# A change to a kernel

A Trainium2 kernel in raw Bass. Each change is traced through the code before it is run; then its result is given, and at the end why.

## The inputs

From the reference program:

~~~python
kernel_name = 'mk_decoder_postln_d1_seqx_r8_5469e0'
~~~

The reference program's inputs, by name, type and shape:

~~~text
x: float32 [16, 64, 512]
ctx_4096: float32 [16, 64, 512]
L0_attn_Wq: float32 [512, 512]
L0_attn_Wk: float32 [512, 128]
L0_attn_Wv: float32 [512, 128]
L0_attn_Wo: float32 [512, 512]
L0_xattn_Wq: float32 [512, 64]
L0_xattn_Wkv: float32 [1024, 64]
L0_xattn_Wout: float32 [64, 512]
L0_xattn_b_out: float32 [64]
L0_xattn_g: float32 [1, 64, 1]
L0_ffn_gate_w: float32 [16, 512]
L0_ffn_bias: float32 [16]
L0_ffn_Wg: float32 [16, 256, 512]
L0_ffn_Wu: float32 [16, 256, 512]
L0_ffn_Wd: float32 [16, 512, 256]
L0_ffn_Sg: float32 [256, 512]
L0_ffn_Su: float32 [256, 512]
L0_ffn_Sd: float32 [512, 256]
~~~

## The kernel

This version passes the check below. Parts that the changes do not touch are left out, as marked.

~~~python
from contextlib import ExitStack
import concourse.bass as bass
import concourse.mybir as mybir
import numpy as np
F32, F16, BF16, U32 = mybir.dt.float32, mybir.dt.float16, mybir.dt.bfloat16, mybir.dt.uint32
ALU = mybir.AluOpType
ACT = mybir.ActivationFunctionType
AX = mybir.AxisListType
B, S, H = 16, 64, 512
PAIRS = B // 2
HC = H // 128
NHQ, NHKV, D = 32, 8, 16
REP = NHQ // NHKV
NKV = NHKV * D
XH, XD = 8, 64
E, TOPK, I = 16, 4, 256
EPS = 1e-5
WS = 64.0
NEG = -1e30
# ... lines 20 to 24 left out
def due(count):
    return not isinstance(count, int) or count > 0
def decoder_layer(nc, d):
    ctx = ExitStack()
    with ctx:
        def sb(name, shape, dt=F32):
            return ctx.enter_context(nc.sbuf_tensor(name, shape, dt))
        pairs_stack = ExitStack()
        def sb_pairs(name, shape, dt=F32):
            return pairs_stack.enter_context(nc.sbuf_tensor(name, shape, dt))
        def sem(name):
            return ctx.enter_context(nc.semaphore(name))
        ident = sb("ident", [128, 128])
        eps = sb("eps", [128, 1])
        gbias = sb("gbias", [128, E])
# ... lines 40 to 44 left out
        before = sb("before", [128, E, E])
        rope = sb_pairs("rope", [128, 2, 16])
        kmask = sb_pairs("kmask", [128, NHKV])
        mask_q = sb_pairs("mask_q", [128, 128], BF16)
        mask_k = sb_pairs("mask_k", [128, NHKV, S], BF16)
        onesbd = sb_pairs("onesbd", [128, 128])
        wqkv_h = sb_pairs("wqkv_h", [128, HC, 768], F16)
        wqkv_l = sb_pairs("wqkv_l", [128, HC, 768], F16)
        wo = sb_pairs("wo", [128, REP, H])
        xwq_h = sb_pairs("xwq_h", [128, H], F16)
        xwq_l = sb_pairs("xwq_l", [128, H], F16)
        xwk_h = sb_pairs("xwk_h", [128, H], F16)
        xwk_l = sb_pairs("xwk_l", [128, H], F16)
        wv_in = sb_pairs("wv_in", [XD, XH, XD])
        wout_in = sb_pairs("wout_in", [XD, XH, XD])
        pbd = sb_pairs("pbd", [128, XH, 2, XD])
        pmean = sb_pairs("pmean", [128, XH])
        xvec = sb_pairs("xvec", [128, 2 + XD])
        bmean = sb_pairs("bmean", [128, 1])
        bc = sb_pairs("bc", [128, 1])
        pause = sb_pairs("pause", [128, 1])
        gw_in = sb_pairs("gw_in", [128, HC, E])
        gw_h = sb_pairs("gw_h", [128, HC, E], F16)
        gw_l = sb_pairs("gw_l", [128, HC, E], F16)
# ... lines 69 to 105 left out
        mask_q_in = prob[:].rearrange("p b g m -> p (b g m)")[:, 0:128]
        mask_k_in = prob[:, 1, 0:NHKV, :]
        zero = sb_pairs("zero", [128, H])
        w_in = k_t[:].rearrange("p b t c -> p (b t c)")[:, 0:HC * 768].rearrange("p (c n) -> p c n", c=HC)
        xw_in = x_q[:].rearrange("p b t c -> p (b t c)")[:, 0:2 * H].rearrange("p (c n) -> p c n", c=2)
# ... lines 111 to 123 left out
        pf = ctx.enter_context(nc.psum_tensor("pf", [128, 512], F32))
        pk = ctx.enter_context(nc.psum_tensor("pk", [128, 1024], F32))
        px = ctx.enter_context(nc.psum_tensor("px", [128, 1024], F32))
# ... lines 127 to 133 stand in the diff
        s_qkt, s_qts, s_kbd, s_sc = (sem(n) for n in ("s_qkt", "s_qts", "s_kbd", "s_sc"))
        s_amax, s_asub, s_aexp, s_asum, s_arec = (sem(n) for n in ("s_amax", "s_asub", "s_aexp", "s_asum", "s_arec"))
        s_anorm, s_pt, s_pts, s_pv, s_ot, s_wo = (sem(n) for n in ("s_anorm", "s_pt", "s_pts", "s_pv", "s_ot", "s_wo"))
        s_ln1, s_rs1 = sem("s_ln1"), sem("s_rs1")
        s_ch, s_cl, s_x1h, s_x1l = (sem(n) for n in ("s_ch", "s_cl", "s_x1h", "s_x1l"))
        s_kmm, s_kmax, s_kneg, s_kexp, s_ktr, s_kts = (sem(n) for n in ("s_kmm", "s_kmax", "s_kneg", "s_kexp", "s_ktr", "s_kts"))
        s_kx, s_kxs, s_m, s_krec, s_mts = (sem(n) for n in ("s_kx", "s_kxs", "s_m", "s_krec", "s_mts"))
        s_qmm, s_qmax, s_qsub, s_qexp, s_qsum, s_qrec = (sem(n) for n in ("s_qmm", "s_qmax", "s_qsub", "s_qexp", "s_qsum", "s_qrec"))
        s_qnorm, s_qtr, s_xq = (sem(n) for n in ("s_qnorm", "s_qtr", "s_xq"))
        s_fin, s_oc, s_osq, s_var, s_vln, s_rst = (sem(n) for n in ("s_fin", "s_oc", "s_osq", "s_var", "s_vln", "s_rst"))
        s_ln2, s_rs2, s_x2st, s_x2t, s_xfh, s_xfl, s_gate, s_score = (
            sem(n) for n in ("s_ln2", "s_rs2", "s_x2st", "s_x2t", "s_xfh", "s_xfl", "s_gate", "s_score"))
        s_y2 = sem("s_y2")
        s_zero, s_ldsh, s_x2w = sem("s_zero"), sem("s_ldsh"), sem("s_x2w")
        s_out = [sem(f"s_out{i}") for i in range(4)]
# ... lines 149 to 176 stand in the diff
                def load_xt(j):
                    if due(j):
                        sp.wait_ge(s_xl, j)
                    sp.dma_start(xt_st[:], d["xt"][bass.ds(j, 1)].rearrange("o p c t -> (o p) c t")).then_inc(s_ld_xt, 16)
                def load_x(j):
                    if due(4 * j - 3):
                        sp.wait_ge(s_ln1, 4 * j - 3)
                    sp.dma_start(x_st[:], d["x"][bass.ds(j, 1)].rearrange("o p h -> (o p) h")).then_inc(s_ld_x, 16)
                def load_c(j):
                    if due(2 * j):
                        sp.wait_ge(s_cl, 2 * j)
                    sp.dma_start(ctx_st[:], d["ctx"][bass.ds(j, 1)].rearrange("o p h -> (o p) h")).then_inc(s_ld_c, 16)
                def load_ct(j):
# ... lines 190 to 227 stand in the diff
                store_x2(PAIRS - 1)
                sp.wait_ge(s_zero, 16)
            @block.tensor
            def _(pe):
                def qkv(j):
                    pe.wait_ge(s_xh, j + 1)
                    pe.wait_ge(s_xl, j + 1)
# ... lines 235 to 238 left out
                    parts = [(xt_h, wqkv_h), (xt_h, wqkv_l), (xt_l, wqkv_h)]
                    for lo, n in ((0, 512), (512, 256)):
                        for i, (x, w) in enumerate(parts):
                            for c in range(HC):
# ... lines 243 to 245 left out
                def turn_qk(j):
# ... lines 247 to 253 left out
                def scores(j, b):
# ... lines 255 to 265 left out
                PT_BANK = [1024, 0, 512, 1024]
                def turn_prob(j, t):
# ... lines 268 to 273 left out
                    for g in range(2):
                        gp = 2 * half + g
                        for rp in range(2):
                            lo = PT_BANK[t] + 256 * g + 128 * rp
                            mm = pe.transpose(pa[:, lo:lo + 128],
# ... lines 279 to 281 left out
                def weigh_values(j):
# ... lines 283 to 289 left out
                def out_proj(j):
                    pe.wait_ge(s_ot, j + 1)
                    for r in range(REP):
# ... lines 293 to 307 stand in the diff
                        pe.wait_ge(s_cl, 2 * j + b + 1)
                    if due(8 * j + u):
                        pe.wait_ge(s_kexp, 8 * j + u)
                    pe.matmul(pk[:, 0:512], xwk_h[:, 128 * dt:128 * dt + 128], cs[:, b, :], start=True, stop=False)
                    pe.matmul(pk[:, 0:512], xwk_l[:, 128 * dt:128 * dt + 128], cs[:, b, :], start=False,
                              stop=True).then_inc(s_kmm, 1)
                def k_turn(j, u):
                    pe.wait_ge(s_kexp, 8 * j + u + 1)
                    if due(8 * j + u):
                        pe.wait_ge(s_kts, 8 * j + u)
                    for t in range(4):
                        mm = pe.transpose(pk[:, 512 + 128 * t:640 + 128 * t], k_e[:, u % 2, 128 * t:128 * t + 128], ident[:])
                    mm.then_inc(s_ktr, 1)
                def k_contract(j):
# ... lines 322 to 328 stand in the diff
                                           start=(t == 0), stop=(t == 3))
# ... lines 330 to 335 stand in the diff
                                       pbd[:, h].rearrange("p b o -> p (b o)"), start=True, stop=True)
                    mm.then_inc(s_m, 1)
                def q_product(j, u):
                    b, nt = u // 4, u % 4
                    if nt == 0:
                        pe.wait_ge(s_x1l, 2 * j + b + 1)
                    if due(8 * j + u):
                        pe.wait_ge(s_qsub, 8 * j + u)
                    pe.matmul(px[:, 0:512], xs[:, b, 128 * nt:128 * nt + 128], xwq_h[:], start=True, stop=False)
                    pe.matmul(px[:, 0:512], xs[:, b, 128 * nt:128 * nt + 128], xwq_l[:], start=False,
                              stop=True).then_inc(s_qmm, 1)
                def q_turn(j, u):
                    pe.wait_ge(s_qnorm, 8 * j + u + 1)
                    if due(8 * j + u):
                        pe.wait_ge(s_xq, 8 * j + u)
# ... lines 351 to 358 stand in the diff
                            mm = pe.matmul(pf[64 * b:64 * b + 64, :], m_t[:, t, b, :], x_q[:, b, t, :],
                                           start=(t == 0), stop=(t == 3))
                    mm.then_inc(s_fin, 1)
                def variance(j):
                    pe.wait_ge(s_osq, j + 1)
                    pe.matmul(pf[:], onesbd[:], osq[:], start=True, stop=True).then_inc(s_var, 1)
                def turn_x2(j):
                    pe.wait_ge(s_ln2, 4 * j + 4)
                    pe.wait_ge(s_vln, j + 1)
                    for c in range(HC):
                        mm = pe.transpose(pf[:, 128 * c:128 * c + 128], x2_st[:, 128 * c:128 * c + 128], ident[:])
                    mm.then_inc(s_x2t, 1)
                def gate(j):
                    pe.wait_ge(s_xfl, j + 1)
                    pe.wait_ge(s_xfh, j + 1)
                    parts = [(xf_h, gw_h), (xf_h, gw_l), (xf_l, gw_h), (xf_l, gw_l)]
                    for i, (x, w) in enumerate(parts):
                        for c in range(HC):
# ... lines 377 to 404 stand in the diff
                                turn_qk(j + 1)
                            if u == 3:
                                scores(j + 1, 0)
                            if u == 4:
                                scores(j + 1, 1)
                            if u == 5:
                                turn_prob(j + 1, 0)
                                turn_prob(j + 1, 1)
                            if u == 6:
                                turn_prob(j + 1, 2)
                                turn_prob(j + 1, 3)
                            if u == 7:
                                weigh_values(j + 1)
                        if prev:
                            if u == 6:
# ... lines 420 to 426 stand in the diff
                    for b in range(2):
                        mm = pe.matmul(pf[64 * b:64 * b + 64, 64 * h:64 * h + 64], wv_in[:, h, :], wout_in[:, h, :],
# ... lines 429 to 437 stand in the diff
                    act.wait_ge(s_ld_xt, 16 * (j + 1))
                    if due(j):
                        act.wait_ge(s_qkv, j)
                    act.activation(xt_h[:], xt_st[:], ACT.Copy).then_inc(s_xh, 1)
                def values(j):
# ... lines 443 to 445 left out
                    for b in range(2):
                        for g in range(2):
                            act.activation(vbd[64 * g:64 * g + 64, b, :, g, :],
                                           pa[64 * b:64 * b + 64, 640:768].rearrange("p (a g d) -> p a g d", a=4, g=2)[:, :, g, :],
                                           ACT.Copy, scale=1 / WS).then_inc(s_vbd, 1)
                def q_out(j):
                    act.wait_ge(s_qkt, j + 1)
                    if due(2 * j):
                        act.wait_ge(s_sc, 2 * j)
                    act.activation(q_t[:].rearrange("p b r q -> p r b q"),
                                   pa[:, 1024:1536].rearrange("p (r b q) -> p r b q", r=REP, b=2), ACT.Copy).then_inc(s_qts, 1)
                def a_exp(j, b):
                    act.wait_ge(s_asub, 2 * j + b + 1)
                    act.activation(prob[:, b], prob[:, b], ACT.Exp, scale=D ** -0.5).then_inc(s_aexp, 1)
                PT_BANK = [1024, 0, 512, 1024]
                def prob_out(j, t):
# ... lines 462 to 468 left out
                def o_out(j):
                    act.wait_ge(s_pv, j + 1)
                    if due(j):
                        act.wait_ge(s_wo, j)
                    act.activation(o_t[:].rearrange("p r b q -> p b r q"),
                                   pa[:, 0:512].rearrange("p (b r q) -> p b r q", r=REP, b=2), ACT.Copy).then_inc(s_ot, 1)
                def root1(j):
                    act.wait_ge(s_ln1, 4 * j + 3)
                    act.activation(ln1[:], mv1[:, 1:2], ACT.Ln, bias=eps[:]).then_inc(s_rs1, 1)
                    act.wait_ge(s_rs1, 2 * j + 1)
                    act.activation(rstd1[:], ln1[:], ACT.Exp, scale=-0.5).then_inc(s_rs1, 1)
                def split_c(j, b):
                    act.wait_ge(s_ld_c, 16 * (j + 1))
                    if due(8 * j - 4 + 4 * b):
                        act.wait_ge(s_kmm, 8 * j - 4 + 4 * b)
                    act.activation(cs[64 * b:64 * b + 64, b, :], ctx_st[64 * b:64 * b + 64, :], ACT.Copy).then_inc(s_ch, 1)
                def split_x1(j, b):
                    act.wait_ge(s_ln1, 4 * j + 4)
                    if due(8 * j - 4 + 4 * b):
                        act.wait_ge(s_qmm, 8 * j - 4 + 4 * b)
                    act.activation(xs[64 * b:64 * b + 64, b, :],
                                   xres[64 * b:64 * b + 64, bass.ds(j, 1), :].rearrange("p o h -> p (o h)"),
                                   ACT.Copy).then_inc(s_x1h, 1)
                def k_exp(j, u):
# ... lines 493 to 509 left out
                def kx_out(j):
                    act.wait_ge(s_kx, j + 1)
                    if due(j):
                        act.wait_ge(s_m, j)
                    act.activation(kx[:], pf[:], ACT.Copy).then_inc(s_kxs, 1)
# ... lines 515 to 532 left out
                def root_o(j):
                    act.wait_ge(s_var, j + 1)
                    act.activation(ort[:], pf[:], ACT.Ln, bias=eps[:]).then_inc(s_vln, 1)
                    act.wait_ge(s_vln, j + 1)
                    act.activation(ort[:], ort[:], ACT.Exp, scale=-0.5).then_inc(s_rst, 1)
                def root2(j):
# ... lines 539 to 541 left out
                    act.activation(rstd2[:], ln2[:], ACT.Exp, scale=-0.5).then_inc(s_rs2, 1)
                def x2t_hi(j):
                    act.wait_ge(s_x2t, j + 1)
                    act.activation(xf_h[:, bass.ds(j, 1)].rearrange("p o c t -> p (o c t)"), pf[:], ACT.Copy).then_inc(s_xfh, 1)
                def score_out(j):
# ... lines 547 to 593 stand in the diff
                            if u == 5:
                                root2(j - 1)
                            if u == 6:
# ... lines 597 to 603 stand in the diff
                                q_out(j + 1)
                            if u in (3, 4):
                                a_exp(j + 1, u - 3)
# ... lines 607 to 625 stand in the diff
                    dve.wait_ge(s_qkv, j + 1)
                    if due(j):
# ... lines 628 to 630 left out
                    dve.tensor_tensor(qk_cos[:].rearrange("p a b c -> p a (b c)"), qk.rearrange("p a b c -> p a (b c)"),
                                      rope[:, 0, :].unsqueeze(1).to_broadcast([128, n, 16]), ALU.mult).then_inc(s_rope, 1)
                    for half in range(2):
                        dve.tensor_tensor(qk_sin[:, :, half, :], qk[:, :, 1 - half, :],
                                          rope[:, 1, 8 * half:8 * half + 8].unsqueeze(1).to_broadcast([128, n, 8]),
                                          ALU.mult).then_inc(s_rope, 1)
                    dve.wait_ge(s_rope, 4 * j + 3)
                    dve.tensor_tensor(qk_cos[:], qk_cos[:], qk_sin[:], ALU.add).then_inc(s_rope, 1)
                def key_blocks(j):
                    dve.wait_ge(s_qkt, j + 1)
                    if due(2 * j):
                        dve.wait_ge(s_sc, 2 * j)
                    dve.tensor_tensor(kbd[:],
                                      pa[:, 768:896].rearrange("p (b m) -> p b m", b=2).unsqueeze(2).to_broadcast([128, 2, NHKV, S]),
                                      kmask[:].unsqueeze(1).unsqueeze(3).to_broadcast([128, 2, NHKV, S]), ALU.mult).then_inc(s_kbd, 1)
                def a_softmax(j, b):
# ... lines 647 to 654 left out
                def a_total(j, b):
# ... lines 656 to 661 left out
                def norm1_stats(j):
# ... lines 663 to 670 left out
                def norm1(j):
                    dve.wait_ge(s_rs1, 2 * j + 2)
                    dve.tensor_scalar(xres[:, bass.ds(j, 1), :].rearrange("p o h -> p (o h)"), y1[:], mv1[:, 0:1], rstd1[:],
                                      ALU.subtract, ALU.mult).then_inc(s_ln1, 1)
                def k_max(j, u):
                    dve.wait_ge(s_kmm, 8 * j + u + 1)
                    if due(8 * j - 7 + u):
                        dve.wait_ge(s_kexp, 8 * j - 7 + u)
                    dve.tensor_reduce(kmx[:, u:u + 1], pk[:, 0:512], AX.X, ALU.min).then_inc(s_kmax, 1)
# ... lines 680 to 696 left out
                def k_sums(j):
                    dve.wait_ge(s_kexp, 8 * j + 8)
                    if due(j):
                        dve.wait_ge(s_mts, j)
                    dve.reciprocal(krec[:], ksum[:]).then_inc(s_krec, 1)
                def m_out(j):
# ... lines 703 to 710 left out
                def norm2_stats(j):
                    dve.wait_ge(s_rst, j + 1)
                    dve.scalar_tensor_tensor(y2[:], oc[:], xvec[:, 1:2], ort[:], ALU.mult, ALU.mult).then_inc(s_ln2, 1)
                    dve.wait_ge(s_ln2, 4 * j + 1)
                    dve.tensor_tensor(y2[:], y2[:], xres[:, bass.ds(j, 1), :].rearrange("p o h -> p (o h)"),
                                      ALU.add).then_inc(s_y2, 1)
# ... lines 717 to 721 left out
                def norm2(j):
# ... lines 723 to 725 left out
                    dve.tensor_scalar(x2_st[:], y2[:], mv2[:, 0:1], rstd2[:], ALU.subtract, ALU.mult).then_inc(s_ln2, 1)
                def x2t_lo(j):
# ... lines 728 to 766 stand in the diff
                                key_blocks(j + 1)
                            if u == 3:
                                a_softmax(j + 1, 0)
                            if u == 4:
                                a_total(j + 1, 0)
                                a_softmax(j + 1, 1)
                            if u == 5:
                                a_total(j + 1, 1)
                        if prev and u == 5:
                            norm2_stats(j - 1)
                dve.memset(vbd[:], 0.0).then_inc(s_setv, 1)
# ... lines 778 to 804 stand in the diff
                    pool.wait_ge(s_arec, 2 * j + b + 1)
                    pool.tensor_tensor(prob[:, b], prob[:, b], arec[:, b, :].unsqueeze(2).to_broadcast([128, 16, S]),
                                       ALU.mult).then_inc(s_anorm, 1)
                def q_norm(j, u):
                    pool.wait_ge(s_qrec, 8 * j + u + 1)
                    q = q_e[:, u % 2, :].rearrange("p (h d) -> p h d", d=XD)
                    pool.tensor_tensor(q, q, qrec[:, u, :].unsqueeze(2).to_broadcast([128, XH, XD]),
                                       ALU.mult).then_inc(s_qnorm, 1)
# ... lines 813 to 816 left out
                def split_x(j):
                    pool.wait_ge(s_ld_xt, 16 * (j + 1))
                    pool.wait_ge(s_xh, j + 1)
                    if due(j):
                        pool.wait_ge(s_qkv, j)
                    pool.tensor_tensor(xt_l[:], xt_st[:], xt_h[:], ALU.subtract).then_inc(s_xl, 1)
                def split_c(j, b):
                    pool.wait_ge(s_ch, 2 * j + b + 1)
                    if due(8 * j - 4 + 4 * b):
                        pool.wait_ge(s_kmm, 8 * j - 4 + 4 * b)
                    pool.tensor_tensor(cs[64 - 64 * b:128 - 64 * b, b, :], ctx_st[64 * b:64 * b + 64, :],
                                       cs[64 * b:64 * b + 64, b, :], ALU.subtract).then_inc(s_cl, 1)
                def split_x1(j, b):
                    pool.wait_ge(s_x1h, 2 * j + b + 1)
                    if due(8 * j - 4 + 4 * b):
                        pool.wait_ge(s_qmm, 8 * j - 4 + 4 * b)
# ... lines 833 to 884 stand in the diff
        sg = sb("sg", [128, 2, I])
        z = sb("z", [128, 2, I])
# ... lines 887 to 895 left out
        SLOT, GUC = WEXP // 6, 4 * I * HC // 2
# ... lines 897 to 949 left out
        PIECES = [(0, 512), (512, GUC)]
# ... lines 951 to 953 left out
        with nc.Block() as block:
# ... lines 955 to 970 left out
            def _(pe):
# ... lines 972 to 1026 left out
                def project(q):
                    own = (q - 2) % 4 // 2
# ... lines 1029 to 1087 left out
            def _(act):
# ... lines 1089 to 1111 left out
                def split_gu(s, piece):
                    lo, hi = PIECES[piece]
# ... lines 1114 to 1116 left out
                def split_x(q):
                    act.activation(xg_h[:, q % 2].rearrange("p c t -> p (c t)"), pa[:, XT[q % 2]], ACT.Copy).then_inc(s_gxh, 1)
# ... lines 1119 to 1174 left out
                with act.Fori(1, n - 1) as p:
# ... lines 1176 to 1183 left out
                act.wait_ge(s_sty[0], 32 * n - 16)
                out(1)
                act.wait_ge(s_y, 4 * n)
# ... lines 1187 to 1192 stand in the diff
                    act.wait_ge(s_rs3, 2 * i + 1)
                    act.activation(rstd3[:, i, :], ln3[:, i, :], ACT.Exp, scale=-0.5).then_inc(s_rs3, 1)
            @block.vector
            def _(dve):
# ... lines 1197 to 1301 left out
                def split_gu(s, piece):
                    lo, hi = PIECES[piece]
                    dve.scalar_tensor_tensor(w_l[:, s, lo:hi], gu_raw[:, s, lo:hi], WS, w_h[:, s, lo:hi],
                                             ALU.mult, ALU.subtract).then_inc(s_gul, 1)
                def split_x(q):
                    dve.tensor_tensor(xg_l[:, q % 2].rearrange("p c t -> p (c t)"), pa[:, XT[q % 2]],
                                      xg_h[:, q % 2].rearrange("p c t -> p (c t)"), ALU.subtract).then_inc(s_gxl, 1)
# ... lines 1309 to 1373 left out
            def _(pool):
                def load_x(t, q, count):
                    pool.tensor_copy(at_x[:, q:q + 1], ids[:, bass.ds(t, 1)]).then_inc(s_stage, 1)
                    pool.wait_ge(s_stage, count + 1)
                    pool.sem_inc(s_passed, 1)
                    pool.indirect_dma_start(xg[:, q], None, x2_rows, bass.IndirectOffsetOnAxis(ap=at_x[:, q:q + 1], axis=0)).then_inc(s_ldx[q], 16)
# ... lines 1380 to 1440 left out
def layouts(i):
# ... lines 1442 to 1445 left out
    wo = i["L0_attn_Wo"].reshape(NHKV, REP, D, H).transpose(1, 0, 2, 3).reshape(REP, 128, H)
    wqkv = np.concatenate([wq, i["L0_attn_Wk"], i["L0_attn_Wv"]], 1)
# ... lines 1448 to 1455 left out
    mask_k = np.where(q[None, :] > q[:, None], np.float32(NEG), np.float32(0))[:, None, :].repeat(NHKV, 1)
    mask_q = np.tile(np.eye(S, dtype=np.float32), (1, 2))
    mask_q, mask_k = (np.concatenate([m, np.zeros_like(m)], 0) for m in (mask_q, mask_k))
# ... lines 1459 to 1492 left out
~~~

## The check

Each version is built for the chip and then run in the instruction-level simulator with its race detector on. The run must end, and the outputs must be finite and agree with the reference within bounds. A version can fail by a data race, a semaphore race, a deadlock, NaN or inf, wrong values, a read of memory that it has not written, or a refusal by the build. The simulator fills memory that was never written with NaN and refuses most reads of bytes that still belong to an earlier tile.

## Change 1, to the kernel above

~~~diff
--- before.py
+++ after.py
@@ -127,7 +127,7 @@
         pgu = pk[:].rearrange("p (i c) -> p i c", i=2)
         py = px[:].rearrange("p (i c) -> p i c", i=2)
         pzt = pf[:, 0:256]
-        s_const, s_wraw = sem("s_const"), sem("s_wraw")
+        s_const, s_wraw, s_wqkv, s_wh, s_wl = (sem(n) for n in ("s_const", "s_wraw", "s_wqkv", "s_wh", "s_wl"))
         s_setv, s_setp, s_seta = sem("s_setv"), sem("s_setp"), sem("s_seta")
         s_ld_xt, s_ld_x, s_ld_c, s_ld_ct = (sem(n) for n in ("s_ld_xt", "s_ld_x", "s_ld_c", "s_ld_ct"))
         s_xh, s_xl, s_qkv, s_rope, s_vbd = (sem(n) for n in ("s_xh", "s_xl", "s_qkv", "s_rope", "s_vbd"))
@@ -149,28 +149,29 @@
         s_route, s_gu, s_sg, s_z, s_zt, s_zh, s_zl, s_y, s_acc = (
             sem(n) for n in ("s_route", "s_gu", "s_sg", "s_z", "s_zt", "s_zh", "s_zl", "s_y", "s_acc"))
         s_stat3, s_rs3, s_norm3 = sem("s_stat3"), sem("s_rs3"), sem("s_norm3")
-        SETA, SETV = 5, 16
-        def walk(eng, attention, iteration):
-            attention(0)
-            iteration(0, True, True, False)
-            iteration(1, True, True, True)
-            with eng.Fori(2, PAIRS - 1) as j:
-                iteration(j, True, True, True)
-            iteration(PAIRS - 1, False, True, True)
-            iteration(PAIRS, False, False, True)
+        SETA, SETV = 3, 15
+        def walk(eng, iteration):
+            iteration(-1, True, True, False, False)
+            iteration(0, True, True, True, False)
+            iteration(1, True, True, True, True)
+            with eng.Fori(2, PAIRS - 2) as j:
+                iteration(j, True, True, True, True)
+            iteration(PAIRS - 2, True, False, True, True)
+            iteration(PAIRS - 1, False, False, True, True)
+            iteration(PAIRS, False, False, False, True)
         def q_tile(j, u, lag):
             v = u - 2 - lag
             return (j, v) if v >= 0 else (j - 1, v + 8)
-        def q_runs(j, u, lag, keys, prev):
-            return keys if u - 2 - lag >= 0 else prev
+        def q_runs(u, lag, own, prev):
+            return own if u - 2 - lag >= 0 else prev
         def k_tile(j, u):
-            return (j, u - 1) if u >= 1 else (j - 1, 7)
-        def k_runs(u, keys, prev):
-            return keys if u >= 1 else prev
+            return (j + 1, u - 1) if u >= 1 else (j, 7)
+        def k_runs(u, ahead, own):
+            return ahead if u >= 1 else own
         CONSTS = [("ident", ident), ("rope", rope), ("kmask", kmask), ("mask_q", mask_q_in), ("mask_k", mask_k_in),
                   ("onesbd", onesbd)]
-        RAW = [("wqkv", w_in), ("wo", wo), ("xw", xw_in), ("wv", wv_in), ("wout", wout_in), ("xvec", xvec),
-               ("gw", gw_in), ("gbias", gbias), ("before", before)]
+        RAW = [("xw", xw_in), ("wv", wv_in), ("wout", wout_in), ("xvec", xvec),
+               ("gw", gw_in), ("wo", wo), ("gbias", gbias), ("before", before)]
         with nc.Block() as block:
             @block.sync
             def _(sp):
@@ -190,38 +191,35 @@
                     if due(j):
                         sp.wait_ge(s_kx, j)
                     sp.dma_start(ctxt_st[:], d["ctxt"][bass.ds(j, 1)].rearrange("o p c t -> (o p) c t")).then_inc(s_ld_ct, 16)
-                def iteration(j, last):
-                    if last < 2:
+                def iteration(j, ahead, more):
+                    if more:
                         load_xt(j + 2)
-                    load_ct(j)
-                    if last < 3:
+                    if ahead:
+                        load_ct(j + 1)
                         load_x(j + 1)
-                        load_c(j + 1)
+                    if more:
+                        load_c(j + 2)
                 def store_x2(j):
                     sp.wait_ge(s_x2st, j + 1)
                     if due(16 * j):
                         sp.wait_ge(s_x2w, 16 * j)
                     sp.dma_start(x2_rows[bass.ds(128 * j, 128)], xres[:, bass.ds(j, 1), :].rearrange("p o h -> p (o h)")).then_inc(s_x2w, 16)
-                for name, tile in RAW[:1]:
-                    sp.dma_start(tile[:], d[name]).then_inc(s_wraw, 16)
+                sp.dma_start(w_in[:], d["wqkv"]).then_inc(s_wqkv, 16)
                 load_xt(0)
+                load_c(0)
                 for name, tile in CONSTS:
                     sp.dma_start(tile[:], d[name]).then_inc(s_const, 16)
-                for name, tile in RAW[1:]:
+                for name, tile in RAW:
                     sp.dma_start(tile[:], d[name]).then_inc(s_wraw, 16)
-                load_c(0)
-                load_x(0)
-                load_xt(1)
-                iteration(0, 1)
-                iteration(1, 1)
+                for j in range(-1, 2):
+                    iteration(j, True, True)
                 with sp.Fori(2, PAIRS - 2) as j:
-                    iteration(j, 1)
+                    iteration(j, True, True)
                     store_x2(j - 2)
                 sp.dma_start(y_rows[128 * TILES // 2:].rearrange("(t p) h -> p t h", p=128),
                              zero[:].unsqueeze(1).to_broadcast([128, TILES // 2, H])).then_inc(s_zero, 16)
-                iteration(PAIRS - 2, 2)
+                iteration(PAIRS - 2, True, False)
                 store_x2(PAIRS - 4)
-                iteration(PAIRS - 1, 3)
                 store_x2(PAIRS - 3)
                 sp.dma_start(sh_raw, d["wsh"]).then_inc(s_ldsh, 16)
                 store_x2(PAIRS - 2)
@@ -293,15 +291,13 @@
                         mm = pe.matmul(pa[:, 512:1024], o_t[:, r].rearrange("p b q -> p (b q)"), wo[:, r, :],
                                        start=(r == 0), stop=(r == REP - 1))
                     mm.then_inc(s_wo, 1)
-                def attention(j):
-                    qkv(j)
-                    turn_qk(j)
-                    scores(j, 0)
-                    scores(j, 1)
-                    for t in range(4):
-                        turn_prob(j, t)
-                    weigh_values(j)
-                    out_proj(j)
+                def setup():
+                    pe.wait_ge(s_wraw, 16 * len(RAW))
+                    for h in range(XH):
+                        for b in range(2):
+                            mm = pe.matmul(pf[64 * b:64 * b + 64, 64 * h:64 * h + 64], wv_in[:, h, :], wout_in[:, h, :],
+                                           start=True, stop=True)
+                    mm.then_inc(s_setp, 1)
                 def k_product(j, u):
                     b, dt = u // 4, u % 4
                     if dt == 0:
@@ -322,7 +318,7 @@
                     pe.wait_ge(s_kts, 8 * j + 8)
                     pe.wait_ge(s_ld_ct, 16 * (j + 1))
                     if due(j):
-                        pe.wait_ge(s_score, j)
+                        pe.wait_ge(s_mts, j)
                     for t in range(4):
                         for b in range(2):
                             mm = pe.matmul(pf[64 * b:64 * b + 64, :], ctxt_st[:, t, 64 * b:64 * b + 64], k_t[:, b, t, :],
@@ -330,6 +326,8 @@
                     mm.then_inc(s_kx, 1)
                 def k_matrix(j):
                     pe.wait_ge(s_kxs, j + 1)
+                    if due(j):
+                        pe.wait_ge(s_score, j)
                     for h in range(XH):
                         p = 64 * (h % 2)
                         mm = pe.matmul(pf[p:p + 64, 128 * (h // 2):128 * (h // 2) + 128], kx[:, 64 * h:64 * h + 64],
@@ -351,8 +349,10 @@
                     for t in range(4):
                         mm = pe.transpose(px[:, 512 + 128 * t:640 + 128 * t], q_e[:, u % 2, 128 * t:128 * t + 128], ident[:])
                     mm.then_inc(s_qtr, 1)
-                def final(j):
+                def final(j, next_too):
                     pe.wait_ge(s_mts, j + 1)
+                    if next_too:
+                        pe.wait_ge(s_kxs, j + 2)
                     pe.wait_ge(s_xq, 8 * j + 8)
                     for t in range(4):
                         for b in range(2):
@@ -377,28 +377,27 @@
                             mm = pe.matmul(pf[:, 0:E], x[:, bass.ds(j, 1), c, :].rearrange("p o t -> p (o t)"), w[:, c, :],
                                            start=(i == 0 and c == 0), stop=(i == 3 and c == HC - 1))
                     mm.then_inc(s_gate, 1)
-                def iteration(j, attend, keys, prev):
+                def iteration(j, ahead, more, own, prev):
                     for u in range(8):
                         qj, qu = q_tile(j, u, 0)
                         tj, tu = q_tile(j, u, 2)
+                        if q_runs(u, 2, own, prev):
+                            q_turn(tj, tu)
+                        if ahead:
+                            k_product(j + 1, u)
+                        if k_runs(u, ahead, own):
+                            k_turn(*k_tile(j, u))
+                        if q_runs(u, 0, own, prev):
+                            q_product(qj, qu)
                         if prev and u == 5:
                             variance(j - 1)
-                        if keys:
-                            k_product(j, u)
-                        if q_runs(j, u, 0, keys, prev):
-                            q_product(qj, qu)
-                        if q_runs(j, u, 2, keys, prev):
-                            q_turn(tj, tu)
-                        if k_runs(u, keys, prev):
-                            k_turn(*k_tile(j, u))
-                        if prev:
-                            if u == 0:
-                                k_contract(j - 1)
-                            if u == 2:
-                                k_matrix(j - 1)
-                            if u == 4:
-                                final(j - 1)
-                        if attend:
+                        if prev and u == 0:
+                            k_matrix(j - 1)
+                        if own and u == 0:
+                            k_contract(j)
+                        if prev and u == 4:
+                            final(j - 1, own)
+                        if ahead:
                             if u == 1:
                                 qkv(j + 1)
                             if u == 2:
@@ -420,7 +419,7 @@
                                 turn_x2(j - 1)
                             if u == 7:
                                 gate(j - 1)
-                        if attend and u == 7:
+                        if ahead and u == 7:
                             out_proj(j + 1)
                 pe.wait_ge(s_wraw, 16 * len(RAW))
                 for h in range(XH):
@@ -429,9 +428,10 @@
                                        start=True, stop=True)
                 mm.then_inc(s_setp, 1)
                 pe.wait_ge(s_const, 16 * len(CONSTS))
+                pe.wait_ge(s_wl, 2)
+                pe.wait_ge(s_seta, SETA)
                 pe.wait_ge(s_setv, SETV)
-                pe.wait_ge(s_seta, SETA)
-                walk(pe, attention, iteration)
+                walk(pe, iteration)
             @block.scalar
             def _(act):
                 def split_x(j):
@@ -547,47 +547,32 @@
                     act.wait_ge(s_gate, j + 1)
                     act.activation(score[:, bass.ds(j, 1), :].rearrange("p o e -> p (o e)"), pf[:, 0:E], ACT.Copy,
                                    scale=-1 / WS).then_inc(s_score, 1)
-                def attention(j):
-                    split_x(j)
-                    values(j)
-                    q_out(j)
-                    a_exp(j, 0)
-                    a_exp(j, 1)
-                    for t in range(4):
-                        prob_out(j, t)
-                    o_out(j)
-                    split_c(j, 0)
-                    split_c(j, 1)
-                    root1(j)
-                    split_x1(j, 0)
-                    split_x1(j, 1)
-                def iteration(j, attend, keys, prev):
+                def iteration(j, ahead, more, own, prev):
                     for u in range(8):
                         qj, qu = q_tile(j, u, 0)
                         tj, tu = q_tile(j, u, 2)
-                        if attend and u == 0:
+                        if ahead and u == 0:
                             split_x(j + 1)
-                        if attend and u == 7:
+                        if ahead and u == 7:
                             o_out(j + 1)
-                        if q_runs(j, u, 2, keys, prev):
+                        if q_runs(u, 2, own, prev):
                             q_tout(tj, tu)
-                        if k_runs(u, keys, prev):
+                        if k_runs(u, ahead, own):
                             k_out(*k_tile(j, u))
-                        if prev:
-                            if u == 1:
-                                kx_out(j - 1)
-                            if u == 5:
-                                root_o(j - 1)
-                        if keys:
-                            k_exp(j, u)
-                        if q_runs(j, u, 0, keys, prev):
+                        if own and u == 1:
+                            kx_out(j)
+                        if prev and u == 5:
+                            root_o(j - 1)
+                        if ahead:
+                            k_exp(j + 1, u)
+                        if q_runs(u, 0, own, prev):
                             q_exp(qj, qu)
-                        if keys and prev:
-                            if u == 0:
-                                split_c(j, 1)
-                                root1(j)
-                            if u in (1, 2):
-                                split_x1(j, u - 1)
+                        if ahead and u == 0:
+                            split_c(j + 1, 1)
+                        if own and u == 0:
+                            root1(j)
+                        if own and u in (1, 2):
+                            split_x1(j, u - 1)
                         if prev:
                             if u == 4:
                                 centre(j - 1)
@@ -597,7 +582,7 @@
                                 x2t_hi(j - 1)
                             if u == 7:
                                 score_out(j - 1)
-                        if attend:
+                        if ahead:
                             if u == 1:
                                 values(j + 1)
                             if u == 2:
@@ -607,19 +592,22 @@
                             if u == 5:
                                 prob_out(j + 1, 0)
                                 prob_out(j + 1, 1)
-                            if u == 6:
-                                split_c(j + 1, 0)
-                                prob_out(j + 1, 2)
-                                prob_out(j + 1, 3)
+                        if more and u == 6:
+                            split_c(j + 2, 0)
+                        if ahead and u == 6:
+                            prob_out(j + 1, 2)
+                            prob_out(j + 1, 3)
                 act.preload_act_table_set("natural_log_exp_and_others")
+                act.wait_ge(s_wqkv, 16)
+                for c in range(0, HC, 2):
+                    act.activation(wqkv_h[:, c:c + 2, :], w_in[:, c:c + 2, :], ACT.Copy, scale=WS).then_inc(s_wh, 1)
+                split_c(0, 0)
                 act.wait_ge(s_wraw, 16 * len(RAW))
-                for lo in range(0, HC, 2):
-                    act.activation(wqkv_h[:, lo:lo + 2, :], w_in[:, lo:lo + 2, :], ACT.Copy, scale=WS).then_inc(s_seta, 1)
+                act.activation(xwk_h[:], xw_in[:, 1, :], ACT.Copy, scale=-1.0).then_inc(s_seta, 1)
                 act.activation(xwq_h[:], xw_in[:, 0, :], ACT.Copy, scale=WS).then_inc(s_seta, 1)
-                act.activation(xwk_h[:], xw_in[:, 1, :], ACT.Copy, scale=-1.0).then_inc(s_seta, 1)
                 act.activation(gw_h[:], gw_in[:], ACT.Copy, scale=WS).then_inc(s_seta, 1)
                 act.wait_ge(s_setv, SETV)
-                walk(act, attention, iteration)
+                walk(act, iteration)
             @block.vector
             def _(dve):
                 def rotate(j):
@@ -728,39 +716,29 @@
                     dve.wait_ge(s_xfh, j + 1)
                     dve.tensor_tensor(xf_l[:, bass.ds(j, 1)].rearrange("p o c t -> p (o c t)"), pf[:],
                                       xf_h[:, bass.ds(j, 1)].rearrange("p o c t -> p (o c t)"), ALU.subtract).then_inc(s_xfl, 1)
-                def attention(j):
-                    rotate(j)
-                    key_blocks(j)
-                    for b in range(2):
-                        a_softmax(j, b)
-                    for b in range(2):
-                        a_total(j, b)
-                    norm1_stats(j)
-                    norm1(j)
-                def iteration(j, attend, keys, prev):
+                def iteration(j, ahead, more, own, prev):
                     for u in range(8):
                         qj, qu = q_tile(j, u, 0)
                         tj, tu = q_tile(j, u, 1)
                         if u == 0 and prev:
-                            k_sums(j - 1)
-                        if u == 0 and prev and keys:
+                            m_out(j - 1)
+                        if u == 0 and own:
+                            k_sums(j)
                             norm1_stats(j)
-                        if u == 1 and prev and keys:
+                        if u == 1 and own:
                             norm1(j)
                         if prev:
                             if u == 6:
                                 norm2(j - 1)
                             if u == 7:
                                 x2t_lo(j - 1)
-                        if q_runs(j, u, 1, keys, prev):
+                        if q_runs(u, 1, own, prev):
                             q_total(tj, tu)
-                        if keys:
-                            k_max(j, u)
-                        if q_runs(j, u, 0, keys, prev):
+                        if ahead:
+                            k_max(j + 1, u)
+                        if q_runs(u, 0, own, prev):
                             q_max(qj, qu)
-                        if prev and u == 2:
-                            m_out(j - 1)
-                        if attend:
+                        if ahead:
                             if u == 1:
                                 rotate(j + 1)
                             if u == 2:
@@ -778,27 +756,31 @@
                 dve.memset(zero[:], 0.0).then_inc(s_setv, 1)
                 dve.memset(pbd[:], 0.0).then_inc(s_setv, 1)
                 dve.memset(eps[:], EPS).then_inc(s_setv, 1)
+                for c in range(0, HC, 2):
+                    dve.wait_ge(s_wh, c // 2 + 1)
+                    dve.scalar_tensor_tensor(wqkv_l[:, c:c + 2, :], w_in[:, c:c + 2, :], WS, wqkv_h[:, c:c + 2, :],
+                                             ALU.mult, ALU.subtract).then_inc(s_wl, 1)
+                dve.wait_ge(s_const, 16 * len(CONSTS))
+                dve.tensor_copy(mask_q[:], mask_q_in).then_inc(s_setv, 1)
+                dve.tensor_copy(mask_k[:], mask_k_in).then_inc(s_setv, 1)
                 dve.wait_ge(s_wraw, 16 * len(RAW))
-                dve.wait_ge(s_const, 16 * len(CONSTS))
+                dve.tensor_reduce(bmean[:], xvec[:, 2:2 + XD], AX.X, ALU.add).then_inc(s_setv, 1)
                 dve.wait_ge(s_seta, SETA)
-                for raw, hi, lo in ((w_in[:], wqkv_h[:], wqkv_l[:]), (xw_in[:, 0, :], xwq_h[:], xwq_l[:]),
-                                    (gw_in[:], gw_h[:], gw_l[:])):
+                for raw, hi, lo in ((xw_in[:, 0, :], xwq_h[:], xwq_l[:]), (gw_in[:], gw_h[:], gw_l[:])):
                     dve.scalar_tensor_tensor(lo, raw, WS, hi, ALU.mult, ALU.subtract).then_inc(s_setv, 1)
                 dve.scalar_tensor_tensor(xwk_l[:], xw_in[:, 1, :], -1.0, xwk_h[:], ALU.mult, ALU.subtract).then_inc(s_setv, 1)
-                dve.tensor_reduce(bmean[:], xvec[:, 2:2 + XD], AX.X, ALU.add).then_inc(s_setv, 1)
                 dve.wait_ge(s_setp, 1)
                 dve.tensor_reduce(pmean[:], pf[:].rearrange("p (h o) -> p h o", o=XD), AX.X, ALU.add).then_inc(s_setv, 1)
-                dve.wait_ge(s_setv, 10)
+                dve.wait_ge(s_setv, 7)
                 dve.scalar_tensor_tensor(bc[:], bmean[:], -1 / XD, xvec[:, 0:1], ALU.mult, ALU.add).then_inc(s_setv, 1)
+                dve.wait_ge(s_setv, 11)
                 dve.tensor_scalar(pmean[:], pmean[:], 1 / XD, None, ALU.mult).then_inc(s_setv, 1)
-                dve.wait_ge(s_setv, 12)
+                dve.wait_ge(s_setv, 13)
                 for b in range(2):
                     rows = slice(64 * b, 64 * b + 64)
                     dve.tensor_tensor(pbd[rows, :, b, :], pf[rows, :].rearrange("p (h o) -> p h o", o=XD),
                                       pmean[rows, :].unsqueeze(2).to_broadcast([64, XH, XD]), ALU.subtract).then_inc(s_setv, 1)
-                dve.tensor_copy(mask_q[:], mask_q_in).then_inc(s_setv, 1)
-                dve.tensor_copy(mask_k[:], mask_k_in).then_inc(s_setv, 1)
-                walk(dve, attention, iteration)
+                walk(dve, iteration)
             @block.gpsimd
             def _(pool):
                 def a_norm(j, b):
@@ -833,52 +815,41 @@
                     pool.tensor_tensor(xs[64 - 64 * b:128 - 64 * b, b, :],
                                        xres[64 * b:64 * b + 64, bass.ds(j, 1), :].rearrange("p o h -> p (o h)"),
                                        xs[64 * b:64 * b + 64, b, :], ALU.subtract).then_inc(s_x1l, 1)
-                def attention(j):
-                    split_x(j)
-                    a_norm(j, 0)
-                    a_norm(j, 1)
-                    pool.wait_ge(s_anorm, 2 * j + 2)
-                    split_c(j, 0)
-                    pool.wait_ge(s_cl, 2 * j + 1)
-                    split_c(j, 1)
-                    pool.wait_ge(s_cl, 2 * j + 2)
-                    split_x1(j, 0)
-                    pool.wait_ge(s_x1l, 2 * j + 1)
-                    split_x1(j, 1)
-                    pool.wait_ge(s_x1l, 2 * j + 2)
-                def iteration(j, attend, keys, prev):
+                def iteration(j, ahead, more, own, prev):
                     for u in range(8):
                         tj, tu = q_tile(j, u, 1)
-                        if attend and u == 0:
+                        if ahead and u == 0:
                             split_x(j + 1)
-                        if keys and prev:
-                            if u == 1:
-                                pool.wait_ge(s_cl, 2 * j + 2)
-                            if u in (2, 3):
-                                if due(2 * j + u - 1):
-                                    pool.wait_ge(s_x1l, 2 * j + u - 1)
-                        if attend and u == 7:
-                            pool.wait_ge(s_cl, 2 * j + 3)
-                        if q_runs(j, u, 1, keys, prev):
+                        if ahead and u == 1:
+                            pool.wait_ge(s_cl, 2 * j + 4)
+                        if own and u in (2, 3):
+                            if due(2 * j + u - 1):
+                                pool.wait_ge(s_x1l, 2 * j + u - 1)
+                        if more and u == 7:
+                            pool.wait_ge(s_cl, 2 * j + 5)
+                        if q_runs(u, 1, own, prev):
                             q_norm(tj, tu)
-                        if keys and prev:
-                            if u < 3:
+                        if u < 3 and prev:
+                            if due(8 * j + u - 2):
+                                pool.wait_ge(s_qnorm, 8 * j + u - 2)
+                        if ahead and u == 0:
+                            pool.wait_ge(s_xl, j + 2)
+                            split_c(j + 1, 1)
+                        if own and u in (1, 2):
+                            split_x1(j, u - 1)
+                        if ahead and u in (4, 5):
+                            a_norm(j + 1, u - 4)
+                        if more and u == 6:
+                            pool.wait_ge(s_anorm, 2 * j + 4)
+                            if own:
                                 if due(8 * j + u - 2):
                                     pool.wait_ge(s_qnorm, 8 * j + u - 2)
-                            if u == 0:
-                                split_c(j, 1)
-                            if u in (1, 2):
-                                split_x1(j, u - 1)
-                        if attend:
-                            if u in (4, 5):
-                                a_norm(j + 1, u - 4)
-                            if u == 6:
-                                if due(8 * j + u - 2):
-                                    pool.wait_ge(s_qnorm, 8 * j + u - 2)
-                                split_c(j + 1, 0)
+                            split_c(j + 2, 0)
                         if prev and u == 7:
                             keep_x2(j - 1)
-                walk(pool, attention, iteration)
+                split_c(0, 0)
+                pool.wait_ge(s_cl, 1)
+                walk(pool, iteration)
         pairs_stack.close()
         w_h = sb("w_h", [128, 2, WEXP], F16)
         w_l = sb("w_l", [128, 2, WEXP], F16)
@@ -1187,6 +1158,7 @@
                 act.wait_ge(s_sty[1], 32 * n - 16)
                 out(2)
                 shared(LATE)
+                act.preload_act_table_set("natural_log_exp_and_others")
                 for i in range(PAIRS):
                     act.wait_ge(s_stat3, 2 * i + 2)
                     act.activation(ln3[:, i, :], mv3[:, i, 1:2], ACT.Ln, bias=eps[:]).then_inc(s_rs3, 1)
~~~

### Trace

1. Hunks in order.
 - Semaphores `s_wqkv`, `s_wh`, `s_wl` are added.
 - `SETA, SETV = 3, 15`; `walk` runs trips -1, 0, 1, a loop over 2..5, then 6, 7, 8, with flags ahead, more, own, prev. `k_tile` moves one pair ahead. `wqkv` leaves `RAW` (8 entries now).
 - SP: `load_ct(j + 1)`, `load_x(j + 1)`, `load_c(j + 2)`; new setup order; `sh_raw` no longer follows a `PAIRS - 1` trip.
 - PE: `attention` goes and a `setup` function appears; `k_contract` waits `s_mts`, `k_matrix` waits `s_score`, `final` may wait `s_kxs`; order inside a slot changes (bank `pf`).
 - ACT: `kx_out(j)`, `k_exp(j + 1, u)`, `split_c(j + 1, 1)`, setup in pieces.
 - DVE: `m_out` moves to u=0, `k_sums(j)`, setup in a new order.
 - Pool: the waits around `split_c` and `split_x1` are re-indexed.
 - The second phase gets one more `preload_act_table_set`.

2. Does `SETV` match? DVE increments: vbd, zero, pbd, eps make 4; mask_q 5, mask_k 6; bmean 7; the two splits 8 and 9; xwk_l 10; pmean reduce 11; bc 12; pmean scale 13; pbd halves 14 and 15. That is 15. `wait_ge(s_setv, 7)` covers bmean, 11 covers the pmean reduce, 13 covers the scaled pmean. All increments come from one engine, and the Trainium skill's VectorE queue is strict FIFO, so no other increment can meet these counts. `s_seta` gets xwk, xwq, gw: 3. `s_wh` and `s_wl` get 2 each.

3. Setup reads. `w_in` lies in `k_t`, 3072 words per partition. It is read by ACT (`s_wh`) and DVE (`s_wl`). The first write to `k_t` is `k_out(0, 0)`, behind `k_turn` on PE, which comes after `pe.wait_ge(s_wl, 2)`. `xw_in` in `x_q` and the masks in `prob` are read before SETV reaches 15; ACT waits SETV, and DVE itself writes `prob` only behind its own `wait_ge(s_setv, 13)`, which covers the mask copies (5 and 6). `pf` from the inline setup matmuls is read by DVE before count 15, and PE waits for that. The function `setup` is never called; the inline matmuls remain, so `s_setp` reaches 1.

4. Can startup stall? SP issues wqkv, xt(0), c(0), consts and raws with no wait. ACT does `wqkv_h`, then `split_c(0, 0)` on `s_ld_c` 16, then `s_wraw` 128. Pool does `split_c(0, 0)` on `s_ch` 1 and waits `s_cl` 1. PE posts `s_setp`, DVE finishes. SP's trip -1 waits `s_xl` 1 and `s_cl` 2, both made in trip -1, u=0. No cycle.

5. First trips of the key path. Trip -1: `k_product(0, u)` needs `s_cl` 1 at u=0, and 2 at u=4; `k_turn(0, u-1)` starts at u=1. Trip 0, u=0: `k_turn(0, 7)`, then `k_contract(0)` with `s_kts` 8 and `s_ld_ct` 16 from SP's trip -1. Trip 7 has own only: `k_turn(7, 7)`, `k_contract(7)`. Trip 8 does `k_matrix(7)` and `final(7, False)`. Every pair is covered once; query tiles 6 and 7 fall in the next trip as prev.

6. Is `pf` overwritten while still read? Middle trip j=3.
 - `k_matrix(2)` waits `s_kxs` 3 (trip 2, u=1) and `s_score` 2 (`score_out(1)`, trip 2, u=7): the last reader is done.
 - `m_out(2)` reads it; `k_contract(3)` waits `s_mts` 3.
 - `kx_out(3)` waits `s_kx` 4 and `s_m` 3, so `kx` has been read by `k_matrix(2)`.
 - `final(2, True)` waits `s_kxs` 4, then variance, turn and gate follow through `s_osq`, `s_vln`, `s_xfl`.
 Each hand-over of the bank has a semaphore, so no two engines meet in it. The body of `m_out` is left out; the counts in `final` and `k_sums` fit one `s_mts` per pair. In trip 8, `final(7)` needs no `s_kxs` 9, since own is False.

7. Could the new u=0 order deadlock? DVE starts with `m_out(2)`, needing `s_m` 3. PE ahead of it does `q_turn(2, 4)` (`s_qnorm` 21, trip 2, u=7), `k_product(4, 0)` (`s_cl` 9 from trip 2, u=6; `s_kexp` 32 from trip 2), `k_turn(3, 7)` (`s_kts` 31, trip 2), `q_product(2, 6)` (`s_qsub` 22, earlier tile). None needs DVE's trip 3. `k_contract(3)` then needs `m_out(2)` and `k_out(3, 7)`, which ACT runs before `k_exp(4, 0)`, the op that needs DVE's `k_max`. No loop.

8. u=5: ACT's `root_o(2)` needs `variance(2)`, which on PE now follows `k_product(4, 5)` (`s_kexp` 37, from ACT u=4), `k_turn(4, 4)` and `q_product(3, 3)`. All their suppliers are at u=4 or earlier. `s_osq` follows `centre(2)` at ACT u=4. This closes.

9. Softmax sums: `k_sums(3)` comes after `m_out(2)` on DVE and waits `s_mts` 3, so `krec` has been read. `k_exp(4, 0)` writing the sums is guarded, if at all, in left-out lines; its distance from `k_sums` is the same as before.

10. Loads. `load_ct(j + 1)` waits `s_kx` j+1, trip j u=0. `load_c(j + 2)` waits `s_cl` 2j+4 from `split_c(j + 1, 1)`, u=0, and is used at u=6. `load_x(j + 1)` waits `s_ln1` 4j+1. In trip 5 `load_c(7)` and `load_xt(7)` go out; trip 6 loads ct and x of pair 7. `store_x2(j - 2)` needs `keep_x2` of trip j-1. All eight stores exist: 0..3 in the loop, then 4, 5, 6, 7.

11. `cs` reuse: `split_c(j + 2, 0)` at u=6 waits `s_kmm` 8j+12, which is `k_product(j + 1, 3)`. `split_c(j + 1, 1)` waits 8j+8. Both are met earlier and protect the slot.

12. Pool between cores: the Trainium skill's GPSIMD page says consecutive Pool instructions do not order the Q7 cores. Trip 0: `s_xl` 2 before `split_c(1, 1)`; `s_cl` 4 at u=1; `s_x1l` 1 and 2 at u=2 and 3; at u=6 `s_anorm` 4 and `s_qnorm` 4 (tile 3 gives exactly 4); u=7 `s_cl` 5. Trip 1, u=1 waits `s_qnorm` 7, just made. Trip 7 has no `split_c`. Counts agree.

13. Does the `sh_raw` load lose an order? Before, it followed `load_ct(7)` waiting `s_kx` 7, then made in trip 7. Now `s_kx` 7 is made in trip 6, u=0, and the last wait is `s_x2st` 6 (trip 6, u=7), which does not imply that `out_proj(7)` is done. Where `sh_raw` lies is left out. It must outlive `pairs_stack.close()`, which points to a persistent tile, but overlap with something live late cannot be excluded from the printed lines.

14. The added table preload only selects the Ln/Exp set before the Ln/Exp loop; the same call stands in the first phase.

15. Forecast: no fault follows from the printed lines. The riskiest new access is `k_contract(j)` writing `pf` in the same slot as `k_matrix(j - 1)`; `pe.wait_ge(s_mts, j)` closes it. What remains is the unseen home of `sh_raw`, where a race is possible. The version is expected to pass.

Verdict before the run: it passes the check (chance of passing: 77 in 100).

### Result

The version passed the check.

## Why change 1 passed

A near version failed with a data race:

~~~text
RaceCondition: Single-core race (core 0)
READ(bmean) without proper synchronization with prior op WRITE(bmean) which is DVE instruction #9, but this READ is only synchronized with DVE instructions through #0.
Prior Instruction I-2575 : DVE TensorReduce wait:S[s_wraw]>=128 out=[dt.float32@bmean_set:[[1, 128], [1, 1]]] in=[dt.float32@xvec_set+2:[[66, 128], [1, 64]]] op=AluOpType.add axis=AxisListType.X  update:S[s_setv]++1
[cut]
~~~

From that version to this one:

~~~diff
--- before.py
+++ after.py
@@ -772,4 +772,5 @@
                 dve.wait_ge(s_setp, 1)
                 dve.tensor_reduce(pmean[:], pf[:].rearrange("p (h o) -> p h o", o=XD), AX.X, ALU.add).then_inc(s_setv, 1)
+                dve.wait_ge(s_setv, 7)
                 dve.scalar_tensor_tensor(bc[:], bmean[:], -1 / XD, xvec[:, 0:1], ALU.mult, ALU.add).then_inc(s_setv, 1)
                 dve.wait_ge(s_setv, 11)
~~~

The easiest place to break is the reordered DVE setup. `bmean` is written by `tensor_reduce` and read shortly after by `scalar_tensor_tensor(bc[:], bmean[:], ...)` on the same engine.

In the earlier kernel `dve.wait_ge(s_setv, 10)` stood before `bc`. There `bmean` was increment 9 and the `pmean` reduce 10, so one wait covered both. The change moves `bmean` up to increment 7 (four memsets, two mask copies, then `bmean`) and replaces the wait by `dve.wait_ge(s_setv, 7)`.

The near version lacks just that line. Before `bc`, DVE then waits only on other semaphores (`s_wh`, `s_const`, `s_wraw`, `s_seta`, `s_setp`), never on its own `s_setv`. The message names READ(bmean) against DVE instruction #9, "only synchronized with DVE instructions through #0". Number 9 fits: four memsets, two `s_wl` ops, two copies, then the reduce that waits `S[s_wraw]>=128`.

The deciding rule comes from the message: queue order on DVE does not count as synchronization. The Trainium skill's VectorE page agrees that a same-engine read-after-write needs a semaphore, but measured that one intervening op removes the stale read. Four DVE ops stand between here, so chip harm from the near version is unclear (not run).

The trace in hindsight. Step 2 decided it: `bmean` is increment 7 and "`wait_ge(s_setv, 7)` covers bmean", with SETV recounted to 15. It did not say that DVE's own queue order would not have sufficed.

Step 13 is false in "the last wait is `s_x2st` 6": `store_x2(PAIRS - 3)` then waits `s_x2w` 16 * 5 = 80. Step 5 is false in "Trip 7 has own only": `iteration(PAIRS - 1, False, False, True, True)` sets prev as well, so `k_matrix(6)` and `final(6, True)` also run there. The other numbers recount correctly.

Step 13's placement of `sh_raw` was a guess, since that line is left out; steps 6, 8 and 9 leaned on left-out bodies of `m_out`, `centre` and `k_exp`. The pass shows that the checker found no race there; the chip is not settled by it. Step 15 named a different riskiest access, which the code also closes.

To carry over. When setup instructions on VectorE are reordered, recount the engine's own semaphore for every write it later reads itself, and check that a wait that covers that write (here one on `s_setv` at or above that count) or an explicit drain stands before the read.
